# A change to a kernel

A Trainium2 kernel in raw Bass. Each change is traced through the code before it is run; then its result is given, and at the end why.

## The inputs

The reference program's inputs, by name, type and shape:

~~~text
x: float32 [4, 512, 256]
ctx_1024: float32 [4, 512, 256]
mask_1x1xSxS2_bf1: bool [1, 1, 512, 512]
mask_BxSxS2_ik1: int32 [4, 512, 512]
mask_BxS2_bf0: bool [4, 512]
L0_attn_w_q: float32 [16, 16, 16]
L0_attn_w_k: float32 [16, 16, 16]
L0_attn_w_v: float32 [16, 16, 16]
L0_xattn_Wv: float32 [16, 16]
L0_xattn_Wk: float32 [16, 16]
L0_xattn_Wq: float32 [16, 16]
L0_xattn_Wo: float32 [256, 256]
L0_xattn_bo: float32 [256]
L0_ffn_sim_matrix: float32 [256, 16]
L0_ffn_gates: float32 [16]
L0_ffn_q_proj: float32 [16, 256, 64]
L0_ffn_k_proj: float32 [16, 256, 64]
L0_ffn_v_proj: float32 [16, 256, 64]
L0_ffn_o_proj: float32 [16, 64, 256]
L1_attn_Wq: float32 [256, 256]
L1_attn_Wkv: float32 [512, 256]
L1_attn_Wo: float32 [256, 256]
L1_xattn_Wq: float32 [256, 256]
L1_xattn_bq: float32 [256]
L1_xattn_Wk: float32 [256, 256]
L1_xattn_bk: float32 [256]
L1_xattn_Wv: float32 [256, 256]
L1_xattn_bv: float32 [256]
L1_xattn_Wo: float32 [256, 256]
L1_xattn_bo: float32 [256]
L1_ffn_W_fc: float32 [1024, 256]
L1_ffn_ln_w: float32 [1024]
L1_ffn_ln_b: float32 [1024]
L1_ffn_W_proj: float32 [256, 1024]
L2_attn_Wqkv: float32 [256, 768]
L2_attn_bqkv: float32 [768]
L2_attn_gamma_q: float32 [256]
L2_attn_beta_q: float32 [256]
L2_attn_gamma_k: float32 [256]
L2_attn_beta_k: float32 [256]
L2_attn_Wo: float32 [256, 256]
L2_attn_bo: float32 [256]
L2_xattn_Wq: float32 [1024, 256]
L2_xattn_bq: float32 [1024]
L2_xattn_Wk: float32 [1024, 256]
L2_xattn_bk: float32 [1024]
L2_xattn_Wv: float32 [1024, 256]
L2_xattn_bv: float32 [1024]
L2_xattn_Wo: float32 [256, 1024]
L2_xattn_bo: float32 [256]
L2_ffn_rms_w: float32 [256]
L2_ffn_gate_w: float32 [8, 256]
L2_ffn_W1: float32 [8, 256, 1024]
L2_ffn_b1: float32 [8, 1024]
L2_ffn_W2: float32 [8, 1024, 256]
L2_ffn_b2: float32 [8, 256]
L3_attn_Wqkv: float32 [256, 768]
L3_attn_Wout: float32 [256, 256]
L3_attn_bout: float32 [256]
L3_xattn_W: float32 [256, 256]
L3_xattn_b: float32 [256]
L3_xattn_D: float32 [1, 256]
L3_ffn_hasher_w: float32 [32, 256]
L3_ffn_keys: float32 [64, 32]
L3_ffn_values_down: float32 [64, 256, 32]
L3_ffn_values_up: float32 [64, 32, 256]
L3_ffn_scale: float32 [1]
~~~

## The kernel

This version passes the check below. Parts that the changes do not touch are left out, as marked.

~~~python
from contextlib import ExitStack, contextmanager
import concourse.bass as bass
import numpy as np
from concourse import mybir
F32 = mybir.dt.float32
BF16 = mybir.dt.bfloat16
F32R = mybir.dt.float32r
I32 = mybir.dt.int32
U32 = mybir.dt.uint32
U8 = mybir.dt.uint8
ALU = mybir.AluOpType
ACT = mybir.ActivationFunctionType
AX = mybir.AxisListType
B, T, D, P = 4, 512, 256, 128
NT, NC = T // P, D // P
H, HD, PITCH = 16, D // 16, 32
GROUPS = H * PITCH // P
PAIRS = H // 2
STACK = 4 * HD
SPARE = 3 * HD
ROUND = 8
DK = 64
F = 1024
EXPERTS, HIDDEN_CHUNKS = 8, F // P
MIX, MIXD = 16, 64
SLOTS, SLOTD = 64, 32
# ... lines 27 to 29 left out
PUT_AT = 6
# ... lines 31 to 71 left out
        self.turn = 0
        self.tensors = 0
        self.psum = ctx.enter_context(nc.psum_tensor("psum", [P, BANKS, BANK], F32))
# ... lines 75 to 83 left out
        self.turn = 1 - self.turn
# ... lines 85 to 91 left out
    def __init__(self, engine, rows, cols, mms, out, finish, split=None):
        self.engine, self.rows, self.cols, self.mms = engine, rows, cols, mms
# ... lines 94 to 100 left out
def finished(eng, p, ps):
# ... lines 102 to 105 left out
    if kind == "act":
        func, bias, scale = args
        kw = {} if bias is None else {"bias": bias}
        return eng.activation(p.out, src, func, scale=scale, **kw)
# ... lines 110 to 125 left out
def products(net, table, name="products"):
# ... lines 127 to 159 left out
def cols_out(engine, w, width, src, m, out, finish=COPY, rows=P, n=T, bias=None):
# ... lines 161 to 163 left out
def rows_out(engine, src, t, w, width, at, n, out, finish=COPY, bias=None, split=None):
# ... lines 165 to 167 left out
        engine, finish = "dve", ("tensor", row.rearrange("p (a b) -> p a b", a=split) if split else row, ALU.add)
    return Product(engine, P, n, summed(terms), out, finish, split)
def layernorm(net, x, xn, xc, bias=None, fetches=(), need=None, parts=None):
    with ExitStack() as ctx:
# ... lines 172 to 174 left out
        with net.block() as (block, sem):
            stats_done, mv_done, rstd_done = sem("stats"), sem("mean and variance"), sem("1/std")
            xn_done, turned_done, guarded = sem("normalised tile"), sem("transposed chunk"), sem("variance + eps")
            high_done, bias_done = sem("tile copied, with its high part"), sem("bias added to a tile")
# ... lines 179 to 183 left out
            def _(pool):
# ... lines 185 to 188 left out
                if bias is not None:
                    if need is not None:
                        pool.wait_ge(need[0], need[1])
                    for t in range(NT):
# ... lines 193 to 195 left out
                        pool.tensor_tensor(x[:, t, :], x[:, t, :], bias, ALU.add).then_inc(bias_done, 1)
# ... lines 197 to 236 left out
def wide_attention(net, q, k, values, width, causal, finish, keep=None, gone=None):
    masked = causal or keep is not None
    with ExitStack() as ctx:
        probs = net.sbuf("probs", [P, 2, T], ctx=ctx)
        scores = net.sbuf("scores", [P, 2, T], ctx=ctx) if masked else None
        kept = net.sbuf("kept", [P, 2, T], ctx=ctx) if keep is not None else None
        probs_t = net.sbuf("probs_t", [P, 2, T], ctx=ctx)
        nmax = net.sbuf("nmax", [P, NT], ctx=ctx)
# ... lines 245 to 247 left out
        with net.block() as (block, sem):
            scores_done, kept_done, max_done, probs_done = sem("scores"), sem("kept"), sem("maximum"), sem("exp")
# ... lines 250 to 252 left out
            def _(pe):
                def score(t):
                    if t >= 2:
                        if masked:
                            pe.wait_ge(max_done, t - 1)
                        else:
                            pe.wait_ge(probs_done, t - 1)
# ... lines 260 to 262 left out
                    mm.then_inc(scores_done, 1)
                score(0)
                for t in range(NT):
                    if t + 1 < NT:
                        score(t + 1)
                    pe.wait_ge(probs_done, t + 1)
# ... lines 269 to 283 left out
            def _(dve):
                def maximum(t):
                    dve.wait_ge(scores_done, t + 1)
                    src = net.psum[:, t % 2, 0:span[t]]
                    if not masked:
                        dve.tensor_reduce(nmax[:, t:t + 1], src, AX.X, ALU.max, negate=True).then_inc(max_done, 1)
                        return
                    if t >= 2:
                        dve.wait_ge(probs_done, t - 1)
                    if keep is not None:
                        dve.tensor_tensor(kept[:, t % 2, :], src, keep, ALU.mult).then_inc(kept_done, 1)
                        dve.wait_ge(kept_done, t + 1)
                        src, mask = kept[:, t % 2, :], gone
                    else:
                        mask = net.causal[:, BANK - span[t]:BANK]
                    dve.tensor_tensor_reduce(scores[:, t % 2, 0:span[t]], src, mask, -1.0, 3e38, ALU.add, ALU.min,
                                             nmax[:, t:t + 1]).then_inc(max_done, 1)
                maximum(0)
                for t in range(NT):
# ... lines 303 to 309 left out
                    dve.wait_ge(probs_done, t + 1)
# ... lines 311 to 315 left out
            def _(act):
                for t in range(NT):
# ... lines 318 to 321 left out
                    act.activation(probs[:, t % 2, 0:span[t]], src, ACT.Exp, bias=nmax[:, t:t + 1],
                                   scale=-1.0 if masked else 1.0, accum_out=total[:, t:t + 1]).then_inc(probs_done, 1)
def many_heads(net, passes, put_in, v, hd, o, pairs, scale, guard=None, causal=False, linear=False, mask_rows=None, mask_cols=None):
# ... lines 325 to 330 left out
    tiles, steps = 2 * NT, NT
    width = hd + 1
    ring = (0, 1, 7) if packed else (0, 1)
    def slot(p, n):
        return tiles * p + n + (turns * (p - 1 + (n >= PUT_AT)) if p else 0)
    def put_slot(p):
        return tiles * (p + 1) + turns * p + (PUT_AT if p + 1 < pairs else 0)
    with ExitStack() as ctx:
        if not linear:
            nmax = net.sbuf("nmax", [P, pairs, NT, 2], ctx=ctx)
            spread = net.sbuf("spread", [P, 2, turns, NT, P], ctx=ctx)
# ... lines 342 to 344 left out
        buffers = 3 if packed else 2
        probs = net.sbuf("probs", [P, buffers, 2, T], ctx=ctx)
        with net.block() as (block, sem):
            cleared, scores_done = sem("spread zeroed"), sem("scores")
            row_read = sem("a turn's bank read: maximum taken, or -max put into q")
            high_done, split_done = sem("high part of -max"), sem("low part of -max")
            turned_done = sem("-max transposed")
            colscores_done, probs_done, cut_done = sem("transposed scores"), sem("exp"), sem("future cut off")
            second_done = sem("linear: scores of a step's second head copied")
            pv_done, o_done = sem("p @ v of a step"), sem("output copied")
            sums_read, inverted = sem("sums kept above zero"), sem("1/sum")
            @block.gpsimd
            def _(pool):
                if not linear:
                    pool.memset(spread[:, :, :, :, :], 0.0).then_inc(cleared, 1)
                if cut:
                    for n in range(pairs * steps):
                        pool.wait_ge(probs_done, n + 1)
                        pool.wait_ge(second_done, n + 1)
                        kt = n % steps
# ... lines 365 to 368 left out
            def _(pe):
                def score(p, n):
                    qt, s = n // 2, slot(p, n)
                    if s >= len(ring):
                        pe.wait_ge(row_read, s - len(ring) + 1)
# ... lines 374 to 381 left out
                    mm.then_inc(scores_done, 1)
                def put(p):
                    pe.wait_ge(split_done, p + 1)
                    for i in range(turns):
                        s = put_slot(p) + i
                        pe.wait_ge(row_read, s - len(ring) + 1)
# ... lines 388 to 391 left out
                def col_scores(n):
                    p, kt = n // steps, n % steps
                    if not linear and kt == 0:
                        pe.wait_ge(row_read, put_slot(p) + turns)
                    if n >= 2:
                        pe.wait_ge(probs_done, n - 1)
                        if linear:
                            pe.wait_ge(second_done, n - 1)
                    lo = kt * P if causal else 0
# ... lines 401 to 411 left out
                    mm.then_inc(colscores_done, 1)
                def weigh(n):
                    p, kt = n // steps, n % steps
                    pe.wait_ge(cut_done if cut else probs_done, n + 1)
                    if packed and kt == 0 and p % 2 == 0 and p:
                        pe.wait_ge(o_done, p // 2)
                    if not packed and kt == 0 and p:
                        pe.wait_ge(o_done, 2 * p)
                    lo = kt * P if causal else 0
# ... lines 421 to 436 left out
                else:
                    for p in range(pairs + lag):
                        for i in range(steps):
# ... lines 440 to 447 left out
                            if 1 <= p <= pairs and i == (PUT_AT // 2 - 1 if p < pairs else 0):
# ... lines 449 to 452 left out
            def _(dve):
                def maximum(p, n):
                    qt, s = n // 2, slot(p, n)
                    w = (qt + 1) * P if causal else T
                    dve.wait_ge(scores_done, tiles * p + n + 1)
                    bank, out = net.psum[:, ring[s % len(ring)], 0:w], nmax[:, p, qt, n % 2:n % 2 + 1]
                    if mask_rows is None:
                        dve.tensor_reduce(out, bank, AX.X, ALU.max, negate=True).then_inc(row_read, 1)
                    else:
                        dve.wait_ge(row_read, s)
                        dve.tensor_tensor_reduce(masked[:, :], bank, mask_rows[:, qt, :], -1.0, 3e38, ALU.add, ALU.min, out)\
                           .then_inc(row_read, 1)
                def split(p):
                    dve.wait_ge(row_read, slot(p, tiles - 1) + 1)
                    m = nmax[:, p, :, :]
# ... lines 468 to 472 left out
                    if packed:
                        both = spread[:, p % 2, 0, :, :].rearrange("p t (j c) -> p t j c", j=2)
                        dve.tensor_copy(both[:, :, :, at].bitcast(F32R), m).then_inc(high_done, 1)
                        dve.wait_ge(high_done, p + 1)
                        dve.tensor_tensor(both[:, :, :, at + 1], m, both[:, :, :, at], ALU.subtract).then_inc(split_done, 1)
                        return
                    for j in range(2):
                        c = (1 - j) * hd
                        dve.tensor_copy(spread[:, p % 2, j, :, c].bitcast(F32R), m[:, :, j]).then_inc(high_done, 1)
                    dve.wait_ge(high_done, 3 * (p + 1))
                    for j in range(2):
                        c = (1 - j) * hd
                        ins = dve.tensor_tensor(spread[:, p % 2, j, :, c + 1], m[:, :, j], spread[:, p % 2, j, :, c], ALU.subtract)
                    ins.then_inc(split_done, 1)
                def put(p):
                    for i in range(turns):
                        dve.wait_ge(turned_done, turns * p + i + 1)
                        tile, where = put_in(p * turns + i)
                        bank = ring[(put_slot(p) + i) % len(ring)]
                        dve.tensor_tensor(tile[where, :], tile[where, :].bitcast(F32), net.psum[where, bank, :],
                                          ALU.add).then_inc(row_read, 1)
                def copy_out(p):
                    dve.wait_ge(pv_done, steps * (p + 1))
                    if packed:
# ... lines 497 to 500 left out
                        ins.then_inc(o_done, 1)
                    else:
                        if p:
                            dve.wait_ge(o_done, 2 * p)
# ... lines 505 to 509 left out
                        for j in range(2):
                            dve.tensor_tensor(o[:, :, 2 * p + j, :], out[:, j, :, 0:hd],
                                              inverse[:, j, :].unsqueeze(2).broadcast_to([P, NT, hd]), ALU.mult).then_inc(o_done, 1)
                if linear:
                    for n in range(pairs * steps):
                        lo = n % steps * P if causal else 0
                        dve.wait_ge(colscores_done, n + 1)
                        if n >= buffers:
                            dve.wait_ge(pv_done, n - buffers + 1)
                        dve.tensor_copy(probs[:, n % buffers, 1, lo:T], net.psum[:, 3 + 2 * (n % 2), lo:T]).then_inc(second_done, 1)
                        if n % (2 * steps) == 1 and n > 1:
                            copy_out(n // steps - 1)
                else:
                    dve.wait_ge(cleared, 1)
                    for p in range(pairs + lag):
                        for n in range(tiles):
                            if p < pairs:
                                maximum(p, n)
                            if not packed and n == 1 and p >= lag + 1:
                                copy_out(p - lag - 1)
                            if n == PUT_AT - 1 and 1 <= p <= pairs:
# ... lines 531 to 536 left out
            def _(act):
                def copy_out(p):
                    act.wait_ge(pv_done, steps * (p + 1))
                    bias = {} if guard is None else {"bias": guard}
                    act.activation(o[:, p // 2, :], net.psum[:, 6, :], ACT.Identity, **bias).then_inc(o_done, 1)
                for n in range(pairs * steps):
                    kt = n % steps
                    lo = kt * P if causal else 0
                    act.wait_ge(colscores_done, n + 1)
                    if n >= buffers:
                        act.wait_ge(pv_done, n - buffers + 1)
                    first = 2 + 2 * (n % 2)
                    if linear:
                        act.activation(probs[:, n % buffers, 0, lo:T], net.psum[:, first, lo:T], ACT.Copy).then_inc(probs_done, 1)
                    else:
                        act.activation(probs[:, n % buffers, :, lo:T], net.psum[:, first:first + 2, lo:T], ACT.Exp, scale=scale)\
                           .then_inc(probs_done, 1)
# ... lines 554 to 557 left out
def stack_parts(net, jobs, qs, ks, v, values, vbias, rope=None):
    v_engine = ["dve" if vbias is not None else alternate(t) for t in range(NT)]
    square = jobs[0][2] is not None
    outputs = 2 * PAIRS
# ... lines 562 to 564 left out
    with ExitStack() as ctx:
# ... lines 566 to 569 left out
        with net.block() as (block, sem):
# ... lines 571 to 577 left out
            def _(pe):
                for t, terms in enumerate(values):
                    for where, lhsT, rhs, start, stop, turn in terms:
                        mm = pe.matmul(net.psum[:, 4 + t, 0:D], lhsT, rhs, start=start, stop=stop)
                    mm.then_inc(v_done, 1)
                for n, (terms, turned_terms, sq) in enumerate(jobs):
# ... lines 584 to 587 left out
                    for which, group in enumerate((terms, turned_terms)):
                        for where, lhsT, rhs, start, stop, turn in group or ():
                            bank = net.psum[:, 2 * n + which, :]
                            if turn:
# ... lines 592 to 611 left out
            def _(pool):
# ... lines 613 to 620 left out
                for j in range(2):
                    pool.memset(ks[halves[1 - j], j:H:2, :].bitcast(F32), 0.0).then_inc(zeroed, 1)
# ... lines 623 to 627 left out
            def _(act):
# ... lines 629 to 632 left out
                for n, (terms, turned_terms, sq) in enumerate(jobs):
                    if square:
                        act.wait_ge(product_done, n + 1)
                        act.activation(value[:, n, :], net.psum[:, 2 * n, :], ACT.Square, bias=sq[1], scale=sq[0])\
                           .then_inc(value_done, 1)
                    act.wait_ge(value_done if rope or square else product_done, n + 1)
                    act.activation(high[:, n, :], source(n), ACT.Identity).then_inc(high_done, 1)
                for m in range(outputs):
                    if by_act[m]:
                        act.wait_ge(placed, m + 1)
                        if m % 2:
                            act.activation(ks[halves[0], m - 1, :], net.psum[halves[0], m % 4, :], ACT.Identity,
                                           bias=net.ones_k[halves[0], :]).then_inc(act_done, 1)
                        else:
                            act.activation(qs[:, m // 2, :], net.psum[:, m % 4, :], ACT.Identity).then_inc(act_done, 1)
            @block.vector
            def _(dve):
# ... lines 650 to 665 left out
                for m in range(outputs):
                    if by_dve[m]:
                        dve.wait_ge(placed, m + 1)
                        if m % 2:
                            dve.tensor_scalar(ks[halves[1], m, :], net.psum[halves[1], m % 4, :], net.ones_k[halves[1], :], None,
                                              ALU.add).then_inc(dve_done, 1)
                        else:
                            dve.tensor_copy(qs[:, m // 2, :], net.psum[:, m % 4, :]).then_inc(dve_done, 1)
def stack_pairs(net, jobs, qs, ks, v, values, vbias, rope=None):
    v_engine = ["dve" if vbias is not None else alternate(t) for t in range(NT)]
    outputs = 2 * PAIRS
    by_act = [m % 2 == 0 for m in range(outputs)]
    by_dve = [m % 2 == 1 for m in range(outputs)]
    with ExitStack() as ctx:
# ... lines 680 to 683 left out
        with net.block() as (block, sem):
# ... lines 685 to 691 left out
            def _(pe):
                for t, terms in enumerate(values):
                    for where, lhsT, rhs, start, stop, turn in terms:
                        mm = pe.matmul(net.psum[:, 4 + t, 0:D], lhsT, rhs, start=start, stop=stop)
                    mm.then_inc(v_done, 1)
                for n, (terms, turned_terms) in enumerate(jobs):
# ... lines 698 to 701 left out
                    for which, group in enumerate((terms, turned_terms)):
                        for where, lhsT, rhs, start, stop, turn in group or ():
# ... lines 704 to 734 left out
            def _(act):
                for t in range(NT):
                    if v_engine[t] == "act":
                        act.wait_ge(v_done, t + 1)
                        act.activation(v[:, t, :, 0:HD], heads_of(t), ACT.Copy).then_inc(v_by_act, 1)
                for n in range(len(jobs)):
                    act.wait_ge(value_done if rope else product_done, n + 1)
                    act.activation(high[:, n, :], source(n), ACT.Identity).then_inc(high_done, 1)
                for m in range(outputs):
                    if by_act[m]:
                        act.wait_ge(placed, m + 1)
                        act.activation(qs[:, m // 2, :], net.psum[:, m % 4, :], ACT.Identity).then_inc(act_done, 1)
            @block.vector
            def _(dve):
                for t in range(NT):
                    if v_engine[t] == "dve":
                        dve.wait_ge(v_done, t + 1)
                        if vbias is None:
                            ins = dve.tensor_copy(v[:, t, :, 0:HD], heads_of(t))
                        else:
                            ins = dve.tensor_tensor(v[:, t, :, 0:HD], heads_of(t), vbias.rearrange("p (h d) -> p h d", h=H), ALU.add)
                        ins.then_inc(v_by_dve, 1)
                if rope:
                    for n in range(len(jobs)):
                        dve.wait_ge(product_done, n + 1)
                        dve.tensor_tensor(value[:, n, :], net.psum[:, 2 * n, :], rope[0], ALU.mult).then_inc(cos_done, 1)
                        dve.tensor_tensor(rotated[:, n, :], net.psum[:, 2 * n + 1, :], rope[1], ALU.mult).then_inc(sin_done, 1)
                for n in range(len(jobs)):
                    dve.wait_ge(high_done, n + 1)
                    dve.tensor_tensor(low[:, n, :], source(n), high[:, n, :].bitcast(F32), ALU.subtract).then_inc(low_done, 1)
                for m in range(outputs):
                    if by_dve[m]:
                        dve.wait_ge(placed, m + 1)
                        dve.tensor_scalar(ks[:, m // 2, :], net.psum[:, m % 4, :], net.ones_k, None, ALU.add).then_inc(dve_done, 1)
# ... lines 769 to 783 stand in the diff
        probs = net.sbuf("probs", [P, buffers, 2, T], ctx=ctx)
        with net.block() as (block, sem):
            cleared, scores_done = sem("spread zeroed"), sem("a tile's scores, both heads")
# ... lines 787 to 793 stand in the diff
                pool.memset(spread[:, :, :, :], 0.0).then_inc(cleared, 1)
# ... lines 795 to 846 stand in the diff
                for p in range(PAIRS + lag):
                    for i in range(steps):
                        if p < PAIRS:
                            row_scores(p, i)
                        if p >= lag:
                            n = (p - lag) * steps + i
                            col_scores(n)
                            if n % 2 and n >= 3:
                                weigh((n - 3) // 2)
                        if 1 <= p <= PAIRS and i == (PUT_AT // 2 - 1 if p < PAIRS else 0):
                            put(p - 1)
# ... lines 858 to 872 stand in the diff
                    both = spread[:, p % 2, :, :].rearrange("p t (j c) -> p t j c", j=2)
                    dve.tensor_copy(both[:, :, :, SPARE].bitcast(F32R), m).then_inc(high_done, 1)
                    dve.wait_ge(high_done, p + 1)
# ... lines 876 to 888 stand in the diff
            @block.scalar
            def _(act):
# ... lines 891 to 905 stand in the diff
def softmax_heads(net, W, x, qsrc, ksrc, scale, causal, guard, jobs=None, rope=None):
    with ExitStack() as ctx:
        qs = net.sbuf("qs", [P, PAIRS, T], F32R, ctx=ctx)
        ks = net.sbuf("ks", [P, PAIRS, T], F32R, ctx=ctx)
        v = net.sbuf("v", [P, NT, H, PITCH], ctx=ctx)
        values = [summed([(ksrc[:, c, t * P:(t + 1) * P], W["wv"][:, c * D:(c + 1) * D]) for c in range(NC)]) for t in range(NT)]
        if jobs is None:
            def jobs(j, c):
                return chunk_terms(*((W["wk"], ksrc) if j else (W["wq"], qsrc)), c), None
        stack_pairs(net, [jobs(j, c) for c in range(NC) for j in range(2)], qs, ks, v, values, None, rope)
        o = net.sbuf("o", [P, GROUPS, T], ctx=ctx)
        heads_of_four(net, qs, ks, v, o, scale, guard=guard, causal=causal)
        divide_and_add(net, x, o, W["wo"])
def divide_and_add(net, x, o, w):
    with ExitStack() as ctx:
        inv = net.sbuf("inv", [P, T], ctx=ctx)
        scaled = net.sbuf("scaled", [P, GROUPS, T], ctx=ctx)
        with net.block() as (block, sem):
            sums_done, inverse_done, spread_done = sem("sums gathered"), sem("1/sum"), sem("1/sum on the heads' partitions")
            scaled_done, out_done = sem("heads scaled"), sem("output product")
            @block.tensor
            def _(pe):
                for c in range(GROUPS):
                    mm = pe.matmul(net.psum[c * PITCH:(c + 1) * PITCH, 0, :], net.gather, o[:, c, :], start=True, stop=True,
                                   tile_position=(0, c * PITCH))
                mm.then_inc(sums_done, 1)
                net.keep_warm(pe, WARM_RECIPROCAL)
                pe.wait_ge(inverse_done, 1)
                def spread(c):
                    if c >= 2:
                        pe.wait_ge(scaled_done, c - 1)
                    pe.matmul(net.psum[:, 1 + c % 2, :], net.scatter[:, c * P:(c + 1) * P], inv[:, :], start=True, stop=True)\
                      .then_inc(spread_done, 1)
                spread(0)
                for c in range(GROUPS):
                    if c + 1 < GROUPS:
                        spread(c + 1)
# ... lines 943 to 968 left out
def narrow_attention(net, W, x, qsrc, ksrc, scale, causal, guard, linear=False, jobs=None, rope=None):
    with ExitStack() as ctx:
        qs = net.sbuf("qs", [P, PAIRS, T], F32R, ctx=ctx)
        ks = net.sbuf("ks", [P, H, T], F32R, ctx=ctx)
        v = net.sbuf("v", [P, NT, H, PITCH], ctx=ctx)
        wv, width, at, bias = (W["wqkv"], 3 * D, 2 * D, W["bqkv"]) if "wqkv" in W else (W["wv"], D, 0, None)
# ... lines 975 to 979 left out
        stack_parts(net, [jobs(j, c) for c in range(NC) for j in range(2)], qs, ks, v, values,
                    None if bias is None else bias[:, at:at + D], rope)
        o = net.sbuf("o", [P, GROUPS, T], ctx=ctx)
        many_heads(net, lambda h: [(ks[:, h, :], qs[:, h // 2, :])], lambda i: (qs[:, i, :], slice(0, P)),
                   lambda kt, h: v[:, kt, h, :], HD, o, PAIRS, scale, guard=guard, causal=causal, linear=linear)
# ... lines 985 to 987 left out
def L0_attn(net, W, x, xn, xc, **_):
    with ExitStack() as ctx:
# ... lines 990 to 1000 left out
        with net.block() as (block, sem):
# ... lines 1002 to 1009 left out
            def _(act):
                act.wait_ge(rotated, 2)
                act.activation(q[:, :, :], q[:, :, :], ACT.Copy, scale=D ** -0.5)
# ... lines 1013 to 1019 left out
def L0_ffn(net, W, x, xn, xc, parts, **_):
    with ExitStack() as ctx:
# ... lines 1022 to 1033 left out
        with net.block() as (block, sem):
            step, colsum_done, sim_done, raw_done, exped, sig_done = (sem("step"), sem("column sums"), sem("similarity"),
                                                                      sem("products"), sem("exp"), sem("sigmoid"))
            floor_done, root_done = sem("sums of squares kept above zero"), sem("1/norms")
            high_done = sem("high part of a matrix")
# ... lines 1039 to 1048 left out
            def _(act):
# ... lines 1050 to 1053 left out
                act.activation(e[:, :, :], e[:, :, :], ACT.Exp).then_inc(exped, 1)
# ... lines 1055 to 1068 left out
            def _(dve):
# ... lines 1070 to 1097 left out
                then(dve.tensor_reduce(anyon[:, :], a[:, :, :], AX.X, ALU.max))
                then(dve.tensor_reduce(mx[:, :], g[:, :, :], AX.X, ALU.max))
# ... lines 1100 to 1114 left out
                then(dve.tensor_reduce(tot[:, :], e[:, :, :], AX.X, ALU.add))
# ... lines 1116 to 1118 left out
        half = MIX // 2
        with net.block() as (block, sem):
            product_done, weighed_done, summed_done = sem("products"), sem("weighed"), sem("summed")
            low_done = sem("low part of the values' matrix")
# ... lines 1123 to 1141 left out
            def _(dve):
                for n, (t, j) in enumerate(jobs):
# ... lines 1144 to 1150 left out
                    dve.tensor_reduce(qkv[:, t, j, :], weighed[:, n % 2, :, :].rearrange("p e d -> p d e"), AX.X, ALU.add)\
# ... lines 1152 to 1154 left out
        products(net, [Product("act", MIXD, T, turned([qkv[:, t, j, :] for t in range(NT)], net.ident), qk[:, j, :],
# ... lines 1156 to 1162 left out
        with net.block() as (block, sem):
# ... lines 1164 to 1172 left out
            def _(pe):
                for t in range(NT):
                    pe.wait_ge(mixed_done, t + 1)
                    flat = mixed[:, t % 2, :, :].rearrange("p e d -> p (e d)")
                    for h in range(2):
                        for c in range(4):
                            mm = pe.transpose(net.psum[:, 2 * t + h, c * P:(c + 1) * P],
                                              flat[:, (4 * h + c) * P:(4 * h + c + 1) * P], net.ident)
# ... lines 1181 to 1192 left out
def L1_xattn(net, W, x, xn, xc, cc, **_):
    with ExitStack() as ctx:
# ... lines 1195 to 1199 left out
        for c in range(NC):
            table.append(cols_out("dve", W["wq"], D, xc, c * P, q[:, c, :], ("scalar", W["bq"][:, c:c + 1], D ** -0.5, ALU.add, ALU.mult)))
            table.append(cols_out("act", W["wk"], D, cc, c * P, k[:, c, :], ("act", ACT.Identity, W["bk"][:, c:c + 1], 1.0)))
# ... lines 1203 to 1209 left out
def ternary(net, W):
    with ExitStack() as ctx:
# ... lines 1212 to 1215 left out
        with net.block() as (block, sem):
# ... lines 1217 to 1222 left out
            def _(dve):
# ... lines 1224 to 1229 left out
                for i, w in enumerate((W["fc"], W["proj"])):
                    then(dve.tensor_reduce(part[:, i:i + 1], w, AX.X, ALU.add, apply_absolute_value=True))
# ... lines 1232 to 1239 left out
def L1_ffn(net, W, x, xn, parts, **_):
    with ExitStack() as ctx:
# ... lines 1242 to 1285 left out
        with net.block() as (block, sem):
# ... lines 1287 to 1294 left out
            def _(act):
                for c in range(chunks):
                    act.wait_ge(turned_done, c + 1)
                    act.activation(hc[:, c, :], net.psum[:, c, :], ACT.Identity, bias=W["ln_b"][:, c:c + 1],
                                   scale=W["ln_w"][:, c:c + 1]).then_inc(value_done, 1)
# ... lines 1300 to 1356 left out
        narrow_attention(net, W, x, xc, xc, 1.0, True, net.guard6, linear=True, jobs=jobs)
def L2_xattn(net, W, x, xn, xc, cc, raw_mask, mask_loaded, room, **_):
    with ExitStack() as ctx:
# ... lines 1360 to 1368 left out
        for r in range(H // ROUND):
            first = r * ROUND
            with net.block() as (block, sem):
                product_done, high_done, low_done = sem("product"), sem("a head's high part"), sem("a pair's low parts")
# ... lines 1373 to 1406 left out
                def _(act):
                    for n in range(products_of_heads):
                        is_k, p = n % 2, first // 2 + n // 2
                        bias = (W["bk"] if is_k else W["bq"])[:, p:p + 1]
                        act.wait_ge(product_done, n + 1)
                        for j, (own, other) in enumerate(((low, up), (up, low))):
# ... lines 1413 to 1415 left out
                            act.activation((ka if is_k else qb)[own, u, :], net.psum[own, n, :], ACT.Identity,
                                           bias=bias[own, :]).then_inc(high_done, 1)
                @block.vector
                def _(dve):
                    for n in range(products_of_heads):
                        is_k, p = n % 2, first // 2 + n // 2
                        bias = (W["bk"] if is_k else W["bq"])[:, p:p + 1]
# ... lines 1423 to 1432 left out
                    bias = W["bv"][:, first * DK:(first + ROUND) * DK].rearrange("p (h d) -> p h d", h=ROUND)
# ... lines 1434 to 1447 left out
def L2_ffn(net, W, x, xn, xc, xr_d, route_d, b, **_):
    with ExitStack() as ctx:
# ... lines 1450 to 1481 left out
        with net.block() as (block, sem):
            step, shifted, exped, ready = sem("step"), sem("logits - max"), sem("exp"), sem("route")
# ... lines 1484 to 1501 left out
            def _(act):
                act.wait_ge(shifted, 1)
                act.activation(e[:, :, :], e[:, :, :], ACT.Exp).then_inc(exped, 1)
# ... lines 1505 to 1509 left out
def place_tokens(net, pos, weight, tiles_of, one_hot, rms, gates_d, xr_d, xs_d):
    cols = B * NT
    with ExitStack() as ctx:
# ... lines 1513 to 1515 left out
        counts, tiles, ends, starts = (sb(name, [P, EXPERTS]) for name in ("counts", "tiles", "ends", "starts"))
# ... lines 1517 to 1581 left out
def expert_tiles(net, rms, tiles_of, one_hot, up_w, down_w, w1, w2, bias_d, xs_d, ys_d):
    with ExitStack() as ctx:
        sb = lambda name, shape, dt=F32: net.sbuf(name, shape, dt, ctx=ctx)
        rows = sb("sorted_rows", [P, TILES, D])
        bias, bias_parts = sb("bias", [P, F + D]), sb("bias_parts", [P, F + D], F32R)
# ... lines 1587 to 1590 left out
        with net.block() as (block, sem):
            rows_loaded, bias_loaded, stored = [sem("sorted rows") for _ in shares], sem("biases"), [sem("outputs stored") for _ in range(2)]
            high_done, low_done = sem("high part of the biases"), sem("low part of the biases")
            turned_done, xt_done = sem("tokens transposed"), sem("tokens scaled")
            up_done, silu_done = sem("a half of up"), sem("silu of a half")
            flipped, ht_done_a, ht_done_d = sem("a half of hidden transposed"), sem("copied by ScalarE"), sem("copied by VectorE")
            y_done, y_read = sem("down"), sem("output copied")
            @block.sync
            def _(sp):
                sp.dma_start(bias[:, :], bias_d).then_inc(bias_loaded, 16)
# ... lines 1601 to 1610 left out
                def share(n):
                    first, last = shares[n]
# ... lines 1613 to 1629 left out
            def _(pe):
                def turn(i):
# ... lines 1632 to 1687 left out
            def _(act):
                act.wait_ge(bias_loaded, 16)
                act.activation(bias_parts[:, :], bias[:, :], ACT.Copy).then_inc(high_done, 1)
# ... lines 1691 to 1715 left out
            def _(dve):
                dve.wait_ge(high_done, 1)
                dve.tensor_tensor(bias_parts[32:64, :], bias[32:64, :], bias_parts[32:64, :].bitcast(F32), ALU.subtract).then_inc(low_done, 1)
                def scale(i):
# ... lines 1720 to 1800 left out
def L3_ffn(net, W, x, xn, xc, **_):
    with ExitStack() as ctx:
# ... lines 1803 to 1806 left out
        parts, gate_c, spread = sb("parts", [P, NT, 2, SLOTS]), sb("gate_c", [P, T], F32R), sb("spread", [P, SLOTS * SLOTD], F32R)
# ... lines 1808 to 1811 left out
        with net.block() as (block, sem):
            step, shifted, exped, ready, turned_done = (sem("step"), sem("values - max"), sem("exp"), sem("gates"),
# ... lines 1814 to 1846 left out
            def _(pool):
                pool.tensor_copy(spread[:, :], W["spread"]).then_inc(spread_done, 1)
# ... lines 1849 to 1851 left out
            def _(act):
                act.wait_ge(shifted, 1)
                act.activation(e[:, :, :], e[:, :, :], ACT.Exp).then_inc(exped, 1)
# ... lines 1855 to 1864 left out
        with net.block() as (block, sem):
            down_done, spread_done, silu_done, weighed = sem("down product"), sem("gates spread"), sem("silu"), sem("weighed")
# ... lines 1867 to 1900 left out
        net = Net(nc, ctx)
        spots, width = offsets(CONSTS)
        consts = net.sbuf("consts", [P, width])
        (net.ident, net.causal, net.gather, net.scatter, net.guard8, net.guard6, net.ones_k, net.iota, net.ones, net.expert_rows, net.half, net.minus_half) = (consts[:, at:at + n] for at, n in spots.values())
        net.ones_pp = net.ones
        net.ident16 = net.sbuf("narrow", [P, P], BF16)[:, :]
        narrow_halves = net.sbuf("narrow_halves", [P, 3, 2, P], BF16)
        net.half_ident, net.half_causal, net.half_causal_cols = (narrow_halves[:, i, :, :] for i in range(3))
# ... lines 1909 to 1911 left out
        net.select = net.sbuf("select", [P, 16, P], F32R)
# ... lines 1913 to 1926 left out
        net.up_loaded = [ctx.enter_context(nc.semaphore(f"experts_up_loaded_{i}")) for i in range(2)]
        net.down_loaded = [ctx.enter_context(nc.semaphore(f"experts_down_loaded_{i}")) for i in range(2)]
        net.routed = ctx.enter_context(nc.semaphore("routed"))
        x_loaded, ctx_loaded = (ctx.enter_context(nc.semaphore(name)) for name in ("x_loaded", "context_loaded"))
        net.scattered = ctx.enter_context(nc.semaphore("rows_in_their_places"))
        net.fetched = [ctx.enter_context(nc.semaphore(f"experts_rows_back_{n}")) for n in range(B)]
# ... lines 1933 to 2081 left out
def pack(i):
    f32 = np.float32
    evens = np.r_[0:D:2, 1:D:2]
    half = D // 2
# ... lines 2086 to 2094 left out
    spread = np.zeros((2 * SLOTS, SLOTS * SLOTD), f32)
    for s in range(SLOTS):
        spread[[s, SLOTS + s], s * SLOTD:(s + 1) * SLOTD] = 1.0
    packs = {
# ... lines 2099 to 2125 left out
        "L3_ffn": dict(hash=by_chunk(i["L3_ffn_hasher_w"].T), keys=on_rows(i["L3_ffn_keys"].T),
                       down=by_chunk(i["L3_ffn_values_down"].transpose(1, 0, 2).reshape(D, SLOTS * SLOTD)),
                       up=by_chunk(i["L3_ffn_values_up"].reshape(SLOTS * SLOTD, D)), spread=spread,
                       scale=np.tile(i["L3_ffn_scale"][None], (P, 1))),
# ... lines 2130 to 2187 left out
def kernel(**inputs):
# ... lines 2189 to 2198 left out
    kept = {name: nc.dram_tensor(name, shape, F32, kind="Internal").ap() for name, shape in
# ... lines 2200 to 2205 left out
~~~

## The check

Each version is built for the chip and then run in the instruction-level simulator with its race detector on. The run must end, and the outputs must be finite and agree with the reference within bounds. A version can fail by a data race, a semaphore race, a deadlock, NaN or inf, wrong values, a read of memory that it has not written, or a refusal by the build. The simulator fills memory that was never written with NaN and refuses most reads of bytes that still belong to an earlier tile. The race detector takes semaphore waits and drains, with what follows from them, as order. Queue order serves between TensorE's matmuls and transposes, except in the row-tile case below; on another engine it does not order a compute instruction's write after an earlier compute instruction's read, whatever the distance. It also counts as data races, when nothing orders them, two engines on one PSUM bank and 32-partition quadrant, reads included; two matmuls from different row tiles of one tiling mode into one bank and quadrant; and two Pool instructions in which different Q7 cores both read or both write the same 16 partitions, the cores being counted from each operand's start partition. A wait on an engine's compute instruction covers its earlier compute instructions. Most reads of SBUF or PSUM bytes last written under another tensor's name are refused, padding included.

## Change 1, to the kernel above

~~~diff
--- before.py
+++ after.py
@@ -769,15 +769,15 @@
 def heads_of_four(net, qs, ks, v, o, scale, guard=None, causal=False):
     lag, buffers = 3, 4
     steps, units = NT, PAIRS // 2
-    tiles = 2 * NT
-    ring = (0, 1, 7)
     halves = [slice(j * STACK, (j + 1) * STACK) for j in range(2)]
-    def slot(p, n):
-        return tiles * p + n + (p - 1 + (n >= PUT_AT) if p else 0)
-    def put_slot(p):
-        return tiles * (p + 1) + p + (PUT_AT if p + 1 < PAIRS else 0)
-    def bank_of(s):
-        return ring[s % len(ring)]
+    def row_turn(p, qt):
+        return NT * p + qt + (p - 1 + (qt >= PUT_AT // 2) if p else 0)
+    def put_turn(p):
+        return NT * (p + 1) + p + (PUT_AT // 2 if p + 1 < PAIRS else 0)
+    def first_bank(turn):
+        return 2 * (turn % 2)
+    def col_bank(n, j):
+        return 4 + (2 * n + j) % 3
     with ExitStack() as ctx:
         nmax = net.sbuf("nmax", [P, PAIRS, NT, 2], ctx=ctx)
         spread = net.sbuf("spread", [P, 2, NT, P], ctx=ctx)
@@ -787,7 +787,7 @@
             row_read = sem("a turn's bank read: maximum taken, or -max put into q")
             high_done, split_done = sem("high part of -max"), sem("low part of -max")
             turned_done = sem("-max transposed")
-            colscores_done, probs_done = sem("transposed scores"), sem("exp")
+            colscores_done, probs_done = sem("transposed scores, both heads"), sem("exp of a head")
             pv_done, o_done = sem("p @ v of four heads over a key tile"), sem("output copied")
             @block.gpsimd
             def _(pool):
@@ -795,52 +795,51 @@
             @block.tensor
             def _(pe):
                 def row_scores(p, qt):
-                    s = slot(p, 2 * qt)
-                    if s + 1 >= len(ring):
-                        pe.wait_ge(row_read, s + 2 - len(ring))
+                    turn = row_turn(p, qt)
+                    if turn >= 2:
+                        pe.wait_ge(row_read, turn - 1)
                     w = (qt + 1) * P if causal else T
                     for j, half in enumerate(halves):
-                        mm = pe.matmul(net.psum[:, bank_of(s + j), 0:w], qs[half, p, qt * P:(qt + 1) * P], ks[half, p, 0:w],
+                        mm = pe.matmul(net.psum[:, first_bank(turn) + j, 0:w], qs[half, p, qt * P:(qt + 1) * P], ks[half, p, 0:w],
                                        start=True, stop=not causal)
                     if causal:
                         for i in range(2):
                             for j, half in enumerate(halves):
-                                mm = pe.matmul(net.psum[:, bank_of(s + j), qt * P:w], net.half_ident[half, i, :],
+                                mm = pe.matmul(net.psum[:, first_bank(turn) + j, qt * P:w], net.half_ident[half, i, :],
                                                net.half_causal[half, i, :], start=False, stop=i == 1)
                     mm.then_inc(scores_done, 1)
                 def put(p):
                     pe.wait_ge(split_done, p + 1)
-                    s = put_slot(p)
-                    pe.wait_ge(row_read, s - len(ring) + 1)
+                    pe.wait_ge(row_read, put_turn(p) - 1)
                     for t in range(NT):
-                        mm = pe.transpose(net.psum[:, bank_of(s), t * P:(t + 1) * P], spread[:, p % 2, t, :], net.ident)
+                        mm = pe.transpose(net.psum[:, first_bank(put_turn(p)), t * P:(t + 1) * P], spread[:, p % 2, t, :], net.ident)
                     mm.then_inc(turned_done, 1)
                 def col_scores(n):
                     m, i = n // 2, n % 2
                     g, kt = m // steps, m % steps
                     p = 2 * g + i
                     if kt == 0 and i == 0:
-                        pe.wait_ge(row_read, put_slot(2 * g + 1) + 1)
-                    if n >= 2:
-                        pe.wait_ge(probs_done, n - 1)
+                        pe.wait_ge(row_read, put_turn(2 * g + 1) + 1)
+                    if n:
+                        pe.wait_ge(probs_done, 2 * n - 1)
                     lo = kt * P if causal else 0
                     for j, half in enumerate(halves):
-                        mm = pe.matmul(net.psum[:, 2 + 2 * (n % 2) + j, lo:T], ks[half, p, kt * P:(kt + 1) * P], qs[half, p, lo:T],
+                        mm = pe.matmul(net.psum[:, col_bank(n, j), lo:T], ks[half, p, kt * P:(kt + 1) * P], qs[half, p, lo:T],
                                        start=True, stop=not causal)
                     if causal:
                         for i in range(2):
                             for j, half in enumerate(halves):
-                                mm = pe.matmul(net.psum[:, 2 + 2 * (n % 2) + j, lo:lo + P], net.half_ident[half, i, :],
+                                mm = pe.matmul(net.psum[:, col_bank(n, j), lo:lo + P], net.half_ident[half, i, :],
                                                net.half_causal_cols[half, i, :], start=False, stop=i == 1)
                     mm.then_inc(colscores_done, 1)
                 def weigh(m):
                     g, kt = m // steps, m % steps
-                    pe.wait_ge(probs_done, 2 * m + 2)
+                    pe.wait_ge(probs_done, 4 * m + 4)
                     if kt == 0 and g:
                         pe.wait_ge(o_done, g)
                     lo = kt * P if causal else 0
                     for u in range(4):
-                        mm = pe.matmul(net.psum[u * PITCH:(u + 1) * PITCH, 6, lo:T], v[:, kt, 4 * g + u, :],
+                        mm = pe.matmul(net.psum[u * PITCH:(u + 1) * PITCH, 7, lo:T], v[:, kt, 4 * g + u, :],
                                        probs[:, (2 * m + u // 2) % buffers, u % 2, lo:T],
                                        start=kt == 0, stop=kt == steps - 1, tile_position=(0, u * PITCH))
                     mm.then_inc(pv_done, 1)
@@ -858,15 +857,13 @@
                 weigh(units * steps - 1)
             @block.vector
             def _(dve):
-                def maximum(p, n):
-                    qt, s = n // 2, slot(p, n)
+                def maxima(p, qt):
+                    first = first_bank(row_turn(p, qt))
                     w = (qt + 1) * P if causal else T
-                    if n % 2 == 0:
-                        dve.wait_ge(scores_done, NT * p + qt + 1)
-                    dve.tensor_reduce(nmax[:, p, qt, n % 2:n % 2 + 1], net.psum[:, bank_of(s), 0:w], AX.X, ALU.max,
-                                      negate=True).then_inc(row_read, 1)
+                    dve.wait_ge(scores_done, NT * p + qt + 1)
+                    dve.tensor_reduce(nmax[:, p, qt, :], net.psum[:, first:first + 2, 0:w], AX.X, ALU.max, negate=True).then_inc(row_read, 1)
                 def split(p):
-                    dve.wait_ge(row_read, slot(p, tiles - 1) + 1)
+                    dve.wait_ge(row_read, row_turn(p, NT - 1) + 1)
                     m = nmax[:, p, :, :]
                     if p >= 2:
                         dve.wait_ge(turned_done, p - 1)
@@ -876,13 +873,13 @@
                     dve.tensor_tensor(both[:, :, :, SPARE + 1], m, both[:, :, :, SPARE], ALU.subtract).then_inc(split_done, 1)
                 def put(p):
                     dve.wait_ge(turned_done, p + 1)
-                    dve.tensor_tensor(qs[:, p, :], qs[:, p, :].bitcast(F32), net.psum[:, bank_of(put_slot(p)), :],
+                    dve.tensor_tensor(qs[:, p, :], qs[:, p, :].bitcast(F32), net.psum[:, first_bank(put_turn(p)), :],
                                       ALU.add).then_inc(row_read, 1)
                 dve.wait_ge(cleared, 1)
                 for p in range(PAIRS):
-                    for n in range(tiles):
-                        maximum(p, n)
-                        if n == PUT_AT - 1 and p:
+                    for qt in range(NT):
+                        maxima(p, qt)
+                        if qt == PUT_AT // 2 - 1 and p:
                             put(p - 1)
                     split(p)
                 put(PAIRS - 1)
@@ -891,15 +888,15 @@
                 def copy_out(g):
                     act.wait_ge(pv_done, steps * (g + 1))
                     bias = {} if guard is None else {"bias": guard}
-                    act.activation(o[:, g, :], net.psum[:, 6, :], ACT.Identity, **bias).then_inc(o_done, 1)
+                    act.activation(o[:, g, :], net.psum[:, 7, :], ACT.Identity, **bias).then_inc(o_done, 1)
                 for n in range(2 * units * steps):
                     lo = n // 2 % steps * P if causal else 0
                     act.wait_ge(colscores_done, n + 1)
                     if n >= buffers:
                         act.wait_ge(pv_done, (n - buffers) // 2 + 1)
-                    first = 2 + 2 * (n % 2)
-                    act.activation(probs[:, n % buffers, :, lo:T], net.psum[:, first:first + 2, lo:T], ACT.Exp, scale=scale)\
-                       .then_inc(probs_done, 1)
+                    for j in range(2):
+                        act.activation(probs[:, n % buffers, j, lo:T], net.psum[:, col_bank(n, j), lo:T], ACT.Exp, scale=scale)\
+                           .then_inc(probs_done, 1)
                     if n % (2 * steps) == 1 and n > 1:
                         copy_out(n // (2 * steps) - 1)
                 copy_out(units - 1)
~~~

### Trace

1. The diff, hunk by hunk.
- Helpers: `tiles`, `ring`, `slot`, `put_slot` and `bank_of` go. `row_turn`, `put_turn`, `first_bank` (0 or 2) and `col_bank` (4, 5, 6 in rotation) come.
- Semaphore labels: `probs_done` now counts one head's exp.
- PE `row_scores`: a turn owns two banks, with a wait on `row_read` of `turn - 1`.
- PE `put`: transposes into `first_bank(put_turn(p))`, with a wait of `put_turn(p) - 1`.
- PE `col_scores`: banks from `col_bank(n, j)`, wait `probs_done >= 2n - 1` for n > 0.
- PE `weigh`: waits for `4m + 4`, writes bank 7 instead of 6.
- DVE `maxima`: one reduce over two banks, one increment. `split`, `put` and the loop are renumbered.
- ACT: `copy_out` reads bank 7, and exp is split into two instructions, each with an increment.

2. Turn numbering, with NT = 4 and PUT_AT // 2 = 3. For p=0, `row_turn` gives 0, 1, 2, 3. For p=1 it gives 4, 5, 6, then 8, and `put_turn(0)` = 4+0+3 = 7. For p=2 it gives 9, 10, 11, 13, and `put_turn(1)` = 8+1+3 = 12. At the end `row_turn(7, 3)` = 28+3+6+1 = 38 and `put_turn(7)` = 32+7 = 39. Each of 0 to 39 occurs once.

3. Does each queue run the turns in that order? DVE does three `maxima`, then `put(p-1)` at `qt == PUT_AT // 2 - 1`, then the fourth; `put(PAIRS - 1)` is last. PE runs `row_scores(p, 2)` and then `put(p - 1)` at i = 2, or at i = 0 when p = 8. The orders agree. One increment per turn makes `row_read` equal t+1 after turn t.

4. Row bank reuse. Turn t reuses the pair of turn t-2, whose read raises `row_read` to t-1; the code waits for `turn - 1`. Turn 2 waits for 1, turn 8 for 7 (turn 6 read), turn 38 for 37. `put(0)` at turn 7 waits for 6, so turn 5's banks 2 and 3 are read. `put(7)` waits for 38, turn 37 done. While DVE reads turn t-1, PE fills the other pair, so PE and DVE do not meet in a bank. A put uses only its first bank, and turn 9 waits for 8, which covers the put at turn 7.

5. Row tiles in banks 0 to 3. Half j always writes `first_bank(turn) + j`, so row tile 0 stays in 0 and 2 and row tile 64 in 1 and 3. The 128-row transposes enter 0 or 2 only after the `row_read` wait, which follows DVE's read and through it `scores_done`.

6. The merged reduce. Input `net.psum[:, first:first + 2, 0:w]` is [P, 2, w], output `nmax[:, p, qt, :]` is [P, 2], and `AX.X` removes the innermost axis. The page on advanced engine details in the Trainium skill says that trn2 can read several PSUM banks in one instruction, and there is only one PSUM tensor input. Both banks hold columns 0:w from the first matmuls before `scores_done`, whose increment sits on the last matmul. The wait is `NT * p + qt + 1`, one per `row_scores`. No unwritten column is read.

7. `split`: the wait `row_turn(p, NT - 1) + 1` is 4 for p=0, 9 for p=1, 39 for p=7, each reached by DVE's own earlier instructions. It covers all four maxima, so `m` is visible. The spread reuse wait on `turned_done` is untouched.

8. Column banks. Number the head slots s = 2n + j; bank is 4 + s % 3. n=0: 4, 5; n=1: 6, 4; n=2: 5, 6; n=3: 4, 5. Slot 2n replaces 2n-3 and slot 2n+1 replaces 2n-2. ACT's increment for slot 2n-2 brings `probs_done` to 2n-1, exactly the wait. n=1 waits for 1 (bank 4 read), n=16 for 31, n=31 for 61. The slot that ACT may still read, 2n-1, lies in the third bank.

9. Suspicion: bank 4 takes half 0 at n=0 and half 1 at n=1, which are different row tiles, so queue order does not serve. The chain is: matmuls of n=0, `colscores_done` 1, ACT's exp, `probs_done` 1, PE's wait before n=1. A wait on the last matmul's increment covers the earlier ones. `pe.wait_ge(probs_done, 2 * n - 1)` therefore orders these tiles, and in the same way each later pair, such as slots 3 and 6. Within one call the two halves go to different banks, and the causal matmuls keep their half's bank.

10. The name `i` in `col_scores` is rebound by the causal loop, but `p` and the `kt == 0 and i == 0` test are computed before it.

11. Is q complete before column scores? g=0 waits `put_turn(1) + 1` = 13 at PE p=3; PE issued `put(1)` at p=2. g=3 waits 40 at p=9; `put(7)` was issued at p=8. The increment that brings 40 is DVE's last, so nothing is missing. DVE's write of `qs` after PE's row reads is ordered by `turned_done`.

12. Probability buffers. `weigh(m)` needs exps of n = 2m and 2m+1, both heads: 2(2m+2) = 4m+4. m=0: 4; m=15: 64, the total of 32 × 2 increments. ACT's reuse of buffer n-4 waits `pv_done` of (n-4)//2 + 1, before both heads' writes: n=4 waits 1, n=31 waits 14.

13. Deadlock through the tighter wait? PE runs col(3), weigh(0), col(4), col(5), weigh(1). col(5) needs 9, the first exp of n=4, which needs `pv_done` 1 from weigh(0), already issued. weigh(0) needs only 4. col(7) needs 13, n=6, which needs `pv_done` 2 from weigh(1), issued after col(5). At n=9 ACT does both exps, then `copy_out(0)` waits `pv_done` 4; weigh(3) follows col(9) and needs 16, from n=7. col(11) needs 21, after that copy, and weigh(3) is ahead of it. weigh(4) then waits `o_done` 1. The tail: weigh(14) follows col(31) needing 60, weigh(15) needs 64, and the last copy waits 16. No cycle appears.

14. Bank 7. Only `weigh` writes it and only `copy_out` reads it here; the row ring has left it, and columns use 4 to 6. The four `tile_position` column tiles fall in separate quadrants, `start=kt == 0` covers the full width since lo is 0, and `o_done` guards each new group.

15. Leftover names: the printed body uses no `slot`, `ring`, `bank_of` or `tiles` after the change. Each count has one producing engine, so no wait can be met by other increments. SBUF allocation is unchanged.

16. Weighing: every bank handover has an exact wait. The riskiest new access is half 1's matmul into a bank that half 0 filled one step earlier, closed by the `2 * n - 1` wait. Entry from the preceding block rests on code that is left out. The forecast is a pass.

Verdict before the run: it passes the check (chance of passing: 91 in 100).

### Result

The version passed the check. It also gave the right result on a Trainium2 chip.

## Why change 1 passed

A near version failed with a data race:

~~~text
PsumBankConflict: PSUM bank conflict (core 0): PE WRITE(psum) and the earlier Activation READ(psum) both use PSUM bank 4, partitions 0-31, and nothing orders them: the earlier instruction is Activation instruction #32 and engine PE is only synchronized with Activation instructions through #31.
Prior Instruction I-1225 : ACT Activation wait:S[sem_0_6]>=1 out=[dt.float32@probs_40_set:[[4096, 128], [1, 512]]] in=[dt.float32@psum_set+2048:[[4096, 128], [1, 512]], 0, 0.0625, 0] func=ActivationFunctionType.Exp  update:S[sem_0_7]++1
[cut]
~~~

From that version to this one:

~~~diff
--- before.py
+++ after.py
@@ -821,5 +821,5 @@
                     if kt == 0 and i == 0:
                         pe.wait_ge(row_read, put_turn(2 * g + 1) + 1)
-                    if n >= 2:
+                    if n:
                         pe.wait_ge(probs_done, 2 * n - 1)
                     lo = kt * P if causal else 0
~~~

Banks 4, 5 and 6 rotate by `col_bank(n, j)`: slot s = 2n + j takes 4 + s % 3. n=0 fills banks 4 and 5; n=1 fills 6 and then 4 again. Half 1 of n=1 so overwrites the bank that ACT's first exp reads. Under `if n:`, n=1 waits for `probs_done >= 1`, which that exp's increment meets. In general slots 2n and 2n+1 reuse the banks of 2n-3 and 2n-2, and the exp of slot 2n-2 raises the count to 2n-1, exactly the awaited value; slot 2n-1 lies in the third bank.

The near version had `if n >= 2:`, so n=1 went without a wait. Its message fits: the ACT read waits for a value of 1, reads at `psum_set+2048` (4 × 512, bank 4), increments by 1, and PE is synchronized only through #31 while the read is #32. That read is the exp of n=0, head 0; the PE write, which the message does not print in full, must be n=1's half-1 matmul, since every later column step waits for at least 3, and that covers the read.

The rule, in the check and in the Trainium skill's page on PSUM, is that two engines must not be in one bank and quadrant at once. The same wait also separates the two halves, which are different row tiles, in bank 4. The simulator pass and the chip's right result agree with this.

The trace in hindsight. The forecast was right. Steps 8 and 9 decided it: they single out bank 4 at n=1 and the wait for 1 that protects it, the very place where the near version failed. The recounted turns (0 to 39), waits (1, 31, 61), exp total (64) and tail (60, 64, 16) hold. The pass settles the merged two-bank reduce of step 6 and the schedule of step 13. Step 16 says that entry from the preceding block rests on left-out lines; the result shows no fault there.

To carry over. When a double buffer of two bank pairs becomes a rotation whose length the writes per step do not divide, find the first trip that reuses a bank and check that its wait is not skipped by a guard written for the old period; here reuse begins at n=1, not n=2.
